# A change to a kernel

A Trainium2 kernel in raw Bass. Each change is traced through the code before it is run; then its result is given, and at the end why.

## The inputs

From the reference program:

~~~python
kernel_name = 'mk_audio_tower_d1_tok_audfeat1024_r4_37e0f7'
~~~

The reference program's inputs, by name, type and shape:

~~~text
x: float32 [32, 375, 256]
L0_tok_h0: float32 [8]
L0_attn_W_qkv: float32 [768, 256]
L0_ffn_w1: float32 [256, 1024]
L0_ffn_b1: float32 [1024]
L0_ffn_w2: float32 [1024, 256]
L0_ffn_b2: float32 [256]
~~~

## The kernel

This version passes the check below. Parts that the changes do not touch are left out, as marked.

~~~python
from contextlib import ExitStack
import numpy as np
import concourse.bass as bass
from concourse import mybir
F32 = mybir.dt.float32
F32R = mybir.dt.float32r
I32 = mybir.dt.int32
ALU = mybir.AluOpType
ACT = mybir.ActivationFunctionType
AX = mybir.AxisListType
P = 128
TAPS = 8
BLOCKS, BLOCK, LANE = 4, 25, 32
PACK = BLOCKS * BLOCK
GROUP = 4
COLS = GROUP * PACK
QUANT = 256.0
SEG = 64
ROUND_Q = 1.5 * 2.0 ** 23 / QUANT
ONE_PART = 15.9
class Group:
    def __init__(self, pairs, rest):
        self.rest = rest
        self.par = rest % 2
        self.pairs = pairs
        self.n = 2 * pairs + rest
        self.half = pairs + rest // 2
    def __add__(self, d):
        return Group(self.pairs, self.rest + d)
def after(eng, sem, count):
    if not isinstance(count, int) or count > 0:
        eng.wait_ge(sem, count)
def audio_layer(nc, x, h0, w_qkv, w1, b1, w2, b2, out):
    B, N, D = x.shape
    NOUT = out.shape[1]
    FF = w1.shape[1]
    DC, FC = D // P, FF // P
    HALF = FC // 2
    NG = B // GROUP
    SCALE = float(D) ** -0.5
    EPS = 1e-5
# ... lines 42 to 45 left out
    MID = 2 * BLOCK + TAPS - 2
# ... lines 47 to 51 left out
    SECOND = band_at[2] + x_rows[3]
    BAND = SECOND + LANE
# ... lines 54 to 56 left out
    with ExitStack() as ctx:
        def sb(name, shape, dt=F32):
            return ctx.enter_context(nc.sbuf_tensor(name, shape, dt))
        def sem(name):
            return ctx.enter_context(nc.semaphore(name))
# ... lines 62 to 64 left out
        qk_h, qk_l = sb("qk_h", [P, DC, D], F32R), sb("qk_l", [P, DC, D], F32R)
        wv_h, wv_l = sb("wv_h", [P, DC, D], F32R), sb("wv_l", [P, DC, D], F32R)
        w1_h, w1_l = sb("w1_h", [P, DC, FF], F32R), sb("w1_l", [P, DC, FF], F32R)
        w2_h, w2_l = sb("w2_h", [P, FC, D], F32R), sb("w2_l", [P, FC, D], F32R)
        b1_s = sb("b1_s", [FC, P])
        b1_q = sb("b1_q", [P, FC])
        b2_s = sb("b2_s", [1, D])
        b2_h, b2_l = sb("b2_h", [1, D], F32R), sb("b2_l", [1, D], F32R)
        ones = sb("ones", [1, P], F32R)
        eps = sb("eps", [P, GROUP])
        minus_half = sb("minus_half", [P, GROUP])
        minus_one = sb("minus_one", [P, GROUP])
        next_seg = sb("next_seg", [P, 1])
        round_q = sb("round_q", [P, 1])
        column = sb("column", [P, 2], F32R)
# ... lines 80 to 86 left out
        vareps = sb("vareps", [P, 2, GROUP])
        rstd = sb("rstd", [P, 2, GROUP])
        shift = sb("shift", [P, GROUP])
        xn = sb("xn", [P, 2, GROUP, D])
        x1_h, x1_l = sb("x1_h", [P, DC, COLS], F32R), sb("x1_l", [P, DC, COLS], F32R)
        x2_h, x2_l = sb("x2_h", [P, DC, COLS], F32R), sb("x2_l", [P, DC, COLS], F32R)
        t_h, t_l = sb("t_h", [P, DC, GROUP * P], F32R), sb("t_l", [P, DC, GROUP * P], F32R)
        vs = sb("vs", [PACK, GROUP, D])
        top = sb("top", [P, GROUP])
        minus_top = sb("minus_top", [P, GROUP])
        probs = sb("probs", [P, GROUP, PACK])
        rowsum = sb("rowsum", [P, GROUP])
        rinv = sb("rinv", [P, GROUP])
# ... lines 100 to 105 left out
        gl_h, gl_l = sb("gl_h", [P, FC, GROUP * P], F32R), sb("gl_l", [P, FC, GROUP * P], F32R)
        rounded = sb("rounded", [P, GROUP, D])
        o = sb("o", [P, 2, GROUP, D])
        def raw(tile, chunks, n):
            return tile[:, :, :, :].bitcast(F32).rearrange("p q c n -> p (q c n)")[:, 0:chunks * n].rearrange(
                "p (c n) -> p c n", c=chunks)
# ... lines 112 to 117 left out
        psA = ctx.enter_context(nc.psum_tensor("psA", [P, GROUP, D], F32))
        psB = ctx.enter_context(nc.psum_tensor("psB", [P, 2, 512], F32))
        psC = ctx.enter_context(nc.psum_tensor("psC", [P, 2, 512], F32))
        psH = ctx.enter_context(nc.psum_tensor("psH", [P, 2, 512], F32))
        tokens_B = psB[:, :, :].rearrange("p a (b d) -> p (a b) d", d=D)
        banks = [psB[:, 0, 0:D], psB[:, 1, 0:D], psA[:, 0, :], psA[:, 2, :]]
        banked = [psB[:, :, 0:D], psA[:, :, :].rearrange("p (a b) d -> p a b d", b=2)[:, :, 0, :]]
        def packed(ap):
            return ap.rearrange("p c (k l) -> p (c k) l", l=LANE)[:, :, 0:BLOCK]
        cleared = sem("cleared"); consts = sem("consts"); small_in = sem("small_in"); h0_in = sem("h0_in")
        qkv_in = sem("qkv_in"); w1_in = sem("w1_in"); w2_in = sem("w2_in"); offsets_made = sem("offsets_made")
        taps_placed = sem("taps_placed"); bands_made = sem("bands_made"); lowpass_mm = sem("lowpass_mm")
        lowpass_made = sem("lowpass_made"); qk_mm = sem("qk_mm"); wv_mm = sem("wv_mm")
        qk_split = sem("qk_split"); wv_split = sem("wv_split"); w1_split = sem("w1_split"); b_made = sem("b_made")
        w2_split = sem("w2_split"); w1_squared = sem("w1_squared"); norms_mm = sem("norms_mm")
        bound_done = sem("bound_done"); large_ready = sem("large_ready")
        b1_mm = sem("b1_mm"); b1_made = sem("b1_made")
        x_in = sem("x_in"); conv_done = sem("conv_done"); y_ready = sem("y_ready")
        bn_done, moments_ready, vareps_done, rstd_ready, xn_ready, xt_done, xh_ready, xl_ready = (
            [sem(f"{what}_{n}") for n in (1, 2)] for what in (
                "bn_done", "moments_ready", "vareps_done", "rstd_ready", "xn_ready", "xt_done", "xh_ready", "xl_ready"))
        shift_made = sem("shift_made"); t_done = sem("t_done"); v_done = sem("v_done"); th_ready = sem("th_ready"); tl_ready = sem("tl_ready")
        v_ready = sem("v_ready"); s_done = sem("s_done"); top_done = sem("top_done"); mtop_ready = sem("mtop_ready")
        p_ready = sem("p_ready"); rinv_ready = sem("rinv_ready"); pt_done = sem("pt_done"); pt_ready = sem("pt_ready")
        pv_done = sem("pv_done"); h1_ready = sem("h1_ready")
        h_done = sem("h_done"); k_ready = sem("k_ready"); seg_ready = sem("seg_ready"); gelu_done = sem("gelu_done")
        rest_done = sem("rest_done"); part_done = sem("part_done"); slope_done = sem("slope_done"); line_done = sem("line_done")
        m_ready = sem("m_ready"); g_ready = sem("g_ready"); fo_done = sem("fo_done"); q_ready = sem("q_ready"); held = sem("held")
        fin_ready = sem("fin_ready"); o_free = [sem("o_free_0"), sem("o_free_1")]
        block = ctx.enter_context(nc.Block())
        def run(eng, iteration):
            def straight(i):
                iteration(Group(0, i), *(0 <= i + d < NG for d in (2, 1, 0, -1)))
            for i in (-2, -1, 0):
                straight(i)
            with eng.Fori(0, (NG - 3) // 2) as r:
                iteration(Group(r, 1), True, True, True, True)
                iteration(Group(r, 2), True, True, True, True)
            for i in range(1 + (NG - 3) // 2 * 2, NG + 1):
                straight(i)
        @block.sync
        def _(sp):
            def load(f):
                after(sp, conv_done, f.n)
                for j in range(BLOCKS):
                    sp.dma_start(xs[0:x_rows[j], j, :, :],
                                 x_v[f.n, x_row[j]:x_row[j] + x_rows[j], :, :]).then_inc(x_in, 16)
            def store(e):
                sp.wait_ge(fin_ready, 2 * e.n + 2)
                for j in range(BLOCKS):
                    sp.dma_start(out_v[e.n, BLOCK * j:BLOCK * j + out_rows[j], :, :],
                                 o[LANE * j:LANE * j + out_rows[j], e.par, :, :]).then_inc(o_free[e.par], 16)
            for par in range(2):
                sp.sem_inc(o_free[par], 1)
            sp.dma_start(taps[:, :], h0.partition_broadcast(MID)).then_inc(h0_in, 16)
            load(Group(0, 0))
            sp.dma_start(wqkv_raw, w_qkv.rearrange("(c p) d -> p c d", p=P)).then_inc(qkv_in, 16)
            sp.dma_start(b1_s[:, :], b1.rearrange("(c p) -> c p", p=P)).then_inc(small_in, 16)
            sp.dma_start(b1_row[:, :], b1.rearrange("(a f) -> a f", a=1)).then_inc(small_in, 16)
            sp.dma_start(b2_s[:, :], b2.rearrange("(a d) -> a d", a=1)).then_inc(small_in, 16)
            sp.dma_start(w1_raw, w1.rearrange("(c p) f -> p c f", p=P)).then_inc(w1_in, 16)
            sp.dma_start(w2_raw, w2.rearrange("(c p) d -> p c d", p=P)).then_inc(w2_in, 16)
            def iteration(k, loads, stores):
                if loads:
                    load(k + 3)
                if stores:
                    store(k + -1)
# ... lines 185 to 191 left out
            for par in range(2):
                sp.wait_ge(o_free[par], 16 * BLOCKS * (NG // 2) + 1)
        @block.gpsimd
        def _(pool):
            nc.gpsimd.memset(ident[:, :], 0.0).then_inc(cleared, 1)
            for v, j in enumerate(band_of):
                nc.gpsimd.iota(offset[:, band_at[v]:band_at[v] + x_rows[j]], [[1, x_rows[j]]],
                               base=x_row[j] - in0[j], channel_multiplier=-2,
                               allow_small_or_imprecise_dtypes=True)
            nc.gpsimd.iota(offset[:, SECOND:BAND], [[-2, LANE]], base=0, channel_multiplier=1,
                           allow_small_or_imprecise_dtypes=True).then_inc(cleared, 1)
            pool.wait_ge(cleared, 2)
            nc.gpsimd.affine_select(out=ident[:, :], in_=ident[:, :], compare_op=ALU.not_equal, fill=1.0,
                                    base=0, pattern=[[-1, P]], channel_multiplier=1).then_inc(consts, 1)
            nc.gpsimd.affine_select(out=offset[:, 0:x_rows[0]], in_=offset[:, 0:x_rows[0]],
                                    compare_op=ALU.is_ge, fill=-1.0, base=mid0[0],
# ... lines 208 to 211 left out
            nc.gpsimd.affine_select(out=offset[:, SECOND:BAND], in_=offset[:, SECOND:BAND],
                                    compare_op=ALU.is_ge, fill=-1.0, base=BLOCK - 1,
                                    pattern=[[-1, LANE]], channel_multiplier=0).then_inc(offsets_made, 1)
            nc.gpsimd.memset(eps[:, :], EPS)
            nc.gpsimd.memset(minus_one[:, :], -1.0)
            nc.gpsimd.memset(minus_half[:, :], -0.5).then_inc(consts, 1)
            pool.wait_ge(consts, 2)
            for tile in (t_h, t_l, gl_h, gl_l):
                last = nc.gpsimd.memset(tile[:, :, :].bitcast(F32), 0.0)
            last.then_inc(cleared, 1)
            def inverse_std(g, n):
                pool.wait_ge(moments_ready[n], g.n + 1)
                after(pool, xn_ready[n], g.n)
                nc.gpsimd.tensor_tensor(vareps[:, n, :], moments[:, n, :, 1], eps[:, :],
                                        ALU.add).then_inc(vareps_done[n], 1)
                if n == 0:
                    nc.gpsimd.tensor_tensor(shift[:, :], moments[:, n, :, 0], minus_one[:, :],
                                            ALU.mult).then_inc(shift_made, 1)
                pool.wait_ge(vareps_done[n], g.n + 1)
                nc.gpsimd.tensor_tensor(rstd[:, n, :], vareps[:, n, :], minus_half[:, :],
                                        ALU.pow).then_inc(rstd_ready[n], 1)
                if n == 0:
                    pool.wait_ge(shift_made, 2 * g.n + 1)
                    pool.wait_ge(rstd_ready[n], g.n + 1)
                    nc.gpsimd.tensor_tensor(shift[:, :], shift[:, :], rstd[:, n, :],
                                            ALU.mult).then_inc(shift_made, 1)
            def hold(f):
                pool.wait_ge(h1_ready, f.n + 1)
                pool.wait_ge(o_free[f.par], 16 * BLOCKS * f.half + 1)
                pool.nop(nofuse=True)
                nc.gpsimd.tensor_copy(o[:, f.par, :, :], h1[:, f.par, :, :]).then_inc(held, 1)
            def iteration(k, pre, attn, up, down):
                if pre:
                    inverse_std(k + 2, 0)
                if attn:
                    inverse_std(k + 1, 1)
                    hold(k + 1)
            run(pool, iteration)
        @block.scalar
        def _(act):
            def copy(dst, src, scale=1.0):
                return nc.scalar.activation(dst, src, ACT.Copy, scale=scale)
# ... lines 254 to 258 left out
            def weights():
                act.wait_ge(qk_mm, 1)
                copy(qk_h[:, :, :], psB[:, :, 0:D]).then_inc(qk_split, 1)
                act.wait_ge(wv_mm, 1)
                copy(wv_h[:, :, :], psH[:, 0, :].rearrange("p (c d) -> p c d", c=DC)).then_inc(wv_split, 1)
                act.wait_ge(b1_mm, 1)
                copy(b1_q[:, :], psH[:, 1, 0:FC], QUANT).then_inc(b1_made, 1)
            def ff_weights():
                act.wait_ge(w1_in, 16)
                act.wait_ge(cleared, 3)
                nc.scalar.activation(w1_sq, w1_raw, ACT.Square).then_inc(w1_squared, 1)
                copy(w1_h[:, :, :], w1_raw).then_inc(w1_split, 1)
                act.wait_ge(w2_in, 16)
                copy(w2_h[:, :, :], w2_raw).then_inc(w2_split, 1)
            def activation_size():
                act.wait_ge(w1_split, 2)
                act.wait_ge(w2_split, 2)
                act.wait_ge(norms_mm, 1)
                act.wait_ge(b1_made, 1)
                act.wait_ge(cleared, 3)
                act.wait_ge(large_ready, 1)
                return act.value_load(large[0:1, 0:1], min_val=0, max_val=1)
            def copy_y(n):
                act.wait_ge(conv_done, n.n + 1)
                after(act, h1_ready, n.n - 1)
                copy(y[:, n.par, :, :], psA[:, :, :]).then_inc(y_ready, 1)
            def normalize(g, n, src):
                act.wait_ge(shift_made, 2 * g.n + 2)
                after(act, xt_done[n], g.n)
                for b in range(GROUP):
                    last = nc.scalar.activation(xn[:, n, b, :], src[:, b, :], ACT.Identity,
                                                scale=rstd[:, n, b:b + 1], bias=shift[:, b:b + 1])
                last.then_inc(xn_ready[n], 1)
            def split_x(g, n, dst, src):
                act.wait_ge(xt_done[n], g.n + 1)
                if n == 0:
                    after(act, s_done, g.n)
                else:
                    after(act, h_done, FC * g.n)
                copy(dst[:, :, :].rearrange("p c (k l) -> p (c k) l", l=BLOCK), packed(src)).then_inc(xh_ready[n], 1)
            def split_t(f):
                act.wait_ge(t_done, f.n + 1)
                copy(t_h[:, :, :].rearrange("p c (k l) -> p c k l", l=LANE)[:, :, :, 0:BLOCK],
                     psC[:, :, 0:COLS].rearrange("p c (k l) -> p c k l", l=BLOCK)).then_inc(th_ready, 1)
            def copy_v(f):
                act.wait_ge(v_done, f.n + 1)
                after(act, pv_done, f.n)
                copy(vs[:, :, :], tokens_B[0:PACK, :, :]).then_inc(v_ready, 1)
            def load_exp():
                nc.scalar.activation(exp_used[:, :], round_q[0:1, 0:1], ACT.Exp, scale=0.0)
            def softmax(f):
                act.wait_ge(mtop_ready, f.n + 1)
                after(act, pt_done, f.n)
                after(act, rinv_ready, f.n)
                for b in range(GROUP):
                    last = nc.scalar.activation(probs[:, b, 0:NOUT], psC[:, 0, b * P:b * P + NOUT], ACT.Exp,
                                                bias=minus_top[:, b:b + 1], scale=SCALE,
                                                accum_out=rowsum[:, b:b + 1])
                last.then_inc(p_ready, 1)
            def copy_p(f):
                act.wait_ge(pt_done, f.n + 1)
                after(act, pv_done, f.n)
                copy(probs_t[:, :, :], psC[0:NOUT, 1, :].rearrange("p (b n) -> p b n", b=GROUP)).then_inc(pt_ready, 1)
            def quantize(k, c):
                q = c // HALF
                act.wait_ge(h_done, FC * k.n + c + 1)
                if c % HALF == 0:
                    after(act, g_ready, 2 * k.n + q - 1)
                nc.scalar.activation(kq[:, q, c % HALF, :], psH[:, c % 2, 0:COLS], ACT.Identity,
                                     bias=b1_q[:, c:c + 1], scale=QUANT).then_inc(k_ready, 1)
            def gelu_starts(k, q):
                act.wait_ge(seg_ready, 2 * k.n + q + 1)
                nc.scalar.activation(g0[:, q, :, :], seg[:, q, :, :], ACT.Gelu, scale=1.0 / QUANT)
            def gelu_ends(k, q):
                nc.scalar.activation(g1[:, q, :, :], seg[:, q, :, :], ACT.Gelu, bias=next_seg[:, 0:1],
                                     scale=1.0 / QUANT).then_inc(gelu_done, 1)
            def unquantize(k, q, large_act):
                with act.If(large_act < 1):
                    act.wait_ge(m_ready, 2 * k.n + q + 1)
                    copy(gl_h[:, q * HALF:(q + 1) * HALF, :].rearrange("p c (k l) -> p (c k) l", l=LANE)[:, :, 0:BLOCK],
                         kq[:, q, :, :].rearrange("p c (k l) -> p (c k) l", l=BLOCK), 1.0 / QUANT).then_inc(g_ready, 1)
            def round_out(e, p, last=False):
                act.wait_ge(fo_done, GROUP * e.n + 2 * p + 2)
                if last:
                    act.wait_ge(fin_ready, 2 * e.n)
                src = banked[p] if last else tokens_B[:, 2 * p:2 * p + 2, :]
                nc.scalar.activation(rounded[:, 2 * p:2 * p + 2, :], src,
                                     ACT.Identity, bias=round_q[:, 0:1]).then_inc(q_ready, 1)
            large_act = [None]
            def iteration(k, pre, attn, up, down):
                n, f, e = k + 2, k + 1, k + -1
                first = k.n if isinstance(k.n, int) else None
                if attn:
                    split_t(f)
                    copy_v(f)
                if up:
                    quantize(k, 0)
                    quantize(k, 1)
                if up and not attn:
                    quantize(k, 2)
# ... lines 359 to 389 left out
                    quantize(k, 4)
                    quantize(k, 5)
                if first == -2:
                    weights()
                    ff_weights()
                if pre:
                    split_x(n, 0, x1_h, psB[:, :, :])
                if up and attn:
                    quantize(k, 6)
                    quantize(k, 7)
                if attn:
                    split_x(f, 1, x2_h, psC[:, :, :])
                if up and attn:
                    gelu_starts(k, 1)
                    gelu_ends(k, 1)
                if up:
                    unquantize(k, 0, large_act[0])
                if first == -1:
# ... lines 408 to 410 left out
        def _(dve):
            nc.vector.memset(ones[:, :].bitcast(F32), 1.0)
            nc.vector.memset(column[:, :].bitcast(F32), 1.0)
            nc.vector.memset(next_seg[:, :], SEG / QUANT)
            nc.vector.memset(round_q[:, :], ROUND_Q).then_inc(b_made, 1)
            dve.wait_ge(h0_in, 16)
            dve.wait_ge(offsets_made, 1)
# ... lines 418 to 422 left out
            nc.vector.tensor_reduce(bands[:, :], placed[:, :, :].rearrange("p s n -> p n s"), AX.X,
                                    ALU.add).then_inc(bands_made, 1)
            def split_lo(lo, src, hi):
                return nc.vector.tensor_tensor(lo, src, hi, ALU.subtract)
            def weights():
                dve.wait_ge(qk_split, 1)
                split_lo(qk_l[:, :, :], psB[:, :, 0:D], qk_h[:, :, :].bitcast(F32)).then_inc(qk_split, 1)
                dve.wait_ge(wv_split, 1)
                split_lo(wv_l[:, :, :], psH[:, 0, :].rearrange("p (c d) -> p c d", c=DC),
                         wv_h[:, :, :].bitcast(F32)).then_inc(wv_split, 1)
            def ff_weights():
                dve.wait_ge(small_in, 48)
                nc.vector.tensor_copy(b2_h[:, :], b2_s[:, :]).then_inc(b_made, 1)
                dve.wait_ge(b_made, 2)
                split_lo(b2_l[:, :], b2_s[:, :], b2_h[:, :].bitcast(F32)).then_inc(b_made, 1)
                dve.wait_ge(w1_split, 1)
                split_lo(w1_l[:, :, :], w1_raw, w1_h[:, :, :].bitcast(F32)).then_inc(w1_split, 1)
                dve.wait_ge(w2_split, 1)
                split_lo(w2_l[:, :, :], w2_raw, w2_h[:, :, :].bitcast(F32)).then_inc(w2_split, 1)
            def size_up():
                dve.wait_ge(norms_mm, 1)
                nc.vector.tensor_reduce(bound[:, 0:1], psH[0:1, :, :], AX.XY, ALU.max)
                nc.vector.tensor_reduce(bound[:, 1:2], b1_row, AX.X, ALU.max,
                                        apply_absolute_value=True).then_inc(bound_done, 1)
                dve.wait_ge(bound_done, 1)
                nc.vector.tensor_scalar(bound[:, 2:3], bound[:, 1:2], -1.0, ONE_PART, ALU.mult,
                                        ALU.add).then_inc(bound_done, 1)
                dve.wait_ge(bound_done, 2)
                nc.vector.tensor_scalar(bound[:, 3:4], bound[:, 2:3], 0.0, bound[:, 2:3], ALU.max,
                                        ALU.mult).then_inc(bound_done, 1)
                dve.wait_ge(bound_done, 3)
                nc.vector.tensor_scalar(large[:, :], bound[:, 0:1], float(D), bound[:, 3:4], ALU.mult,
                                        ALU.is_ge).then_inc(large_ready, 1)
            def activation_size():
                dve.wait_ge(large_ready, 1)
                dve.wait_ge(cleared, 3)
                return dve.value_load(large[0:1, 0:1], min_val=0, max_val=1)
            def layer_norm(g, n, src):
                after(dve, moments_ready[n], g.n)
                for b in range(GROUP):
                    last = nc.vector.bn_stats(stats[:, n, b, :], src[:, b, :])
                last.then_inc(bn_done[n], 1)
                dve.wait_ge(bn_done[n], g.n + 1)
                after(dve, xn_ready[n], g.n)
                dve.nop(nofuse=True)
                for b in range(GROUP):
                    last = nc.vector.bn_aggr(moments[:, n, b, :], stats[:, n, b, :])
                last.then_inc(moments_ready[n], 1)
            def normalize(g, n, src):
                dve.wait_ge(rstd_ready[n], g.n + 1)
                after(dve, xt_done[n], g.n)
                for b in range(GROUP):
                    last = nc.vector.tensor_scalar(xn[:, n, b, :], src[:, b, :], moments[:, n, b, 0:1],
                                                   rstd[:, n, b:b + 1], ALU.subtract, ALU.mult)
                last.then_inc(xn_ready[n], 1)
            def split_x(g, n, lo, src, hi):
                dve.wait_ge(xh_ready[n], g.n + 1)
                split_lo(lo[:, :, :].rearrange("p c (k l) -> p (c k) l", l=BLOCK), packed(src),
                         hi[:, :, :].bitcast(F32).rearrange("p c (k l) -> p (c k) l", l=BLOCK)).then_inc(xl_ready[n], 1)
            def split_t(f):
                dve.wait_ge(th_ready, f.n + 1)
                split_lo(t_l[:, :, :].rearrange("p c (k l) -> p c k l", l=LANE)[:, :, :, 0:BLOCK],
                         psC[:, :, 0:COLS].rearrange("p c (k l) -> p c k l", l=BLOCK),
                         t_h[:, :, :].bitcast(F32).rearrange("p c (k l) -> p c k l", l=LANE)[:, :, :, 0:BLOCK]
                         ).then_inc(tl_ready, 1)
            def row_tops(f):
                dve.wait_ge(s_done, f.n + 1)
                after(dve, mtop_ready, f.n)
                nc.vector.tensor_reduce(top[:, :], psC[:, 0, :].rearrange("p (b n) -> p b n", b=GROUP)[:, :, 0:NOUT],
                                        AX.X, ALU.max).then_inc(top_done, 1)
                dve.wait_ge(top_done, f.n + 1)
                after(dve, p_ready, f.n)
                nc.vector.tensor_scalar(minus_top[:, :], top[:, :], -SCALE, None, ALU.mult).then_inc(mtop_ready, 1)
            def inverse_sums(f):
                dve.wait_ge(p_ready, f.n + 1)
                after(dve, h1_ready, f.n)
                nc.vector.reciprocal(rinv[:, :], rowsum[:, :]).then_inc(rinv_ready, 1)
            def residual(f):
                dve.wait_ge(rinv_ready, f.n + 1)
                dve.wait_ge(pv_done, f.n + 1)
                after(dve, held, f.n - 1)
                for b in range(GROUP):
                    last = nc.vector.scalar_tensor_tensor(out=h1[:, f.par, b, :], in0=psA[:, b, :],
                                                          scalar=rinv[:, b:b + 1], in1=y[:, f.par, b, :],
                                                          op0=ALU.mult, op1=ALU.add)
                last.then_inc(h1_ready, 1)
            def segments(k, q):
                dve.wait_ge(k_ready, FC * k.n + (q + 1) * HALF)
                nc.vector.tensor_scalar(seg[:, q, :, :], kq[:, q, :, :], -SEG, None,
                                        ALU.bitwise_and).then_inc(seg_ready, 1)
                dve.wait_ge(seg_ready, 2 * k.n + q + 1)
                nc.vector.tensor_scalar(kq[:, q, :, :], kq[:, q, :, :], SEG - 1, None,
                                        ALU.bitwise_and).then_inc(rest_done, 1)
            def slopes(k, q):
                dve.wait_ge(gelu_done, 2 * k.n + q + 1)
                nc.vector.tensor_tensor(g1[:, q, :, :], g1[:, q, :, :], g0[:, q, :, :],
                                        ALU.subtract).then_inc(slope_done, 1)
            def rises(k, q):
                dve.wait_ge(rest_done, 2 * k.n + q + 1)
                dve.wait_ge(slope_done, 2 * k.n + q + 1)
                nc.vector.scalar_tensor_tensor(out=g1[:, q, :, :], in0=kq[:, q, :, :], scalar=QUANT / SEG,
                                               in1=g1[:, q, :, :], op0=ALU.mult, op1=ALU.mult).then_inc(line_done, 1)
            def lines(k, q):
                dve.wait_ge(line_done, 2 * k.n + q + 1)
                nc.vector.scalar_tensor_tensor(out=kq[:, q, :, :], in0=g0[:, q, :, :], scalar=QUANT,
                                               in1=g1[:, q, :, :], op0=ALU.mult, op1=ALU.add).then_inc(m_ready, 1)
            def two_parts(k, q, large_dve):
                def half(gl):
                    return gl[:, q * HALF:(q + 1) * HALF, :].rearrange("p c (k l) -> p (c k) l", l=LANE)[:, :, 0:BLOCK]
                quanta = kq[:, q, :, :].rearrange("p c (k l) -> p (c k) l", l=BLOCK)
                with dve.If(large_dve > 0):
                    dve.wait_ge(m_ready, 2 * k.n + q + 1)
                    nc.vector.tensor_scalar(half(gl_h), quanta, 1.0 / QUANT, None, ALU.mult).then_inc(part_done, 1)
                    dve.wait_ge(part_done, 2 * k.n + q + 1)
                    nc.vector.scalar_tensor_tensor(out=half(gl_l), in0=quanta, scalar=1.0 / QUANT,
                                                   in1=half(gl_h).bitcast(F32), op0=ALU.mult,
                                                   op1=ALU.subtract).then_inc(g_ready, 1)
            def finish(e, p):
                dve.wait_ge(q_ready, 2 * e.n + p + 1)
                dve.wait_ge(held, e.n + 1)
                two = slice(2 * p, 2 * p + 2)
                nc.vector.scalar_tensor_tensor(out=o[:, e.par, two, :], in0=rounded[:, two, :], scalar=-ROUND_Q,
                                               in1=o[:, e.par, two, :], op0=ALU.add,
                                               op1=ALU.add).then_inc(fin_ready, 1)
            large_dve = [None]
            def iteration(k, pre, attn, up, down):
                n, f, e = k + 2, k + 1, k + -1
                first = k.n if isinstance(k.n, int) else None
                if down:
                    slopes(e, 1)
                if attn:
                    split_t(f)
                if first == -1:
                    size_up()
                if down:
                    rises(e, 1)
                    lines(e, 1)
                if attn:
                    row_tops(f)
                if down:
                    two_parts(e, 1, large_dve[0])
                if pre:
                    dve.wait_ge(y_ready, n.n + 1)
                    layer_norm(n, 0, y[:, n.par, :, :])
                if up:
                    segments(k, 0)
                if attn:
                    inverse_sums(f)
                    residual(f)
                    dve.wait_ge(h1_ready, f.n + 1)
                    layer_norm(f, 1, h1[:, f.par, :, :])
                if up:
                    slopes(k, 0)
                if up and not attn:
                    segments(k, 1)
                if attn:
                    normalize(f, 1, h1[:, f.par, :, :])
                if up:
                    rises(k, 0)
                    lines(k, 0)
                    two_parts(k, 0, large_dve[0])
                if first == -2:
                    weights()
                if pre:
                    split_x(n, 0, x1_l, psB[:, :, :], x1_h)
                if up and attn:
                    segments(k, 1)
                if attn:
                    split_x(f, 1, x2_l, psC[:, :, :], x2_h)
                if down and not up:
                    finish(e + -1, 0)
                    finish(e + -1, 1)
                if down and (attn or not up):
                    finish(e, 0)
                    finish(e, 1)
                if first == -2:
                    ff_weights()
                if first == -1:
                    large_dve[0] = activation_size()
            run(dve, iteration)
        @block.tensor
        def _(pe):
# ... lines 605 to 611 left out
            def weights():
                pe.wait_ge(qkv_in, 16)
                pe.wait_ge(consts, 1)
                for d in range(DC):
                    for c in range(DC):
                        last = nc.tensor.matmul(psB[:, d, 0:D], wqkv_raw[:, c, d * P:(d + 1) * P],
                                                wqkv_raw[:, DC + c, :], start=(c == 0), stop=(c == DC - 1))
                last.then_inc(qk_mm, 1)
                for d in range(DC):
                    for c in range(DC):
                        last = nc.tensor.transpose(psH[:, 0, d * D + c * P:d * D + (c + 1) * P],
                                                   wqkv_raw[:, 2 * DC + c, d * P:(d + 1) * P], ident[:, :])
                last.then_inc(wv_mm, 1)
                pe.wait_ge(small_in, 48)
                nc.tensor.transpose(psH[:, 1, 0:FC], b1_s[:, :], ident[0:FC, 0:FC]).then_inc(b1_mm, 1)
            def column_norms():
                pe.wait_ge(w1_squared, 1)
                pe.wait_ge(b1_made, 1)
                pe.wait_ge(wv_split, 2)
                for n in range(2):
                    for c in range(DC):
                        last = nc.tensor.matmul(psH[0:2, n, :], column[:, :], w1_sq[:, c, n * 512:(n + 1) * 512],
                                                start=(c == 0), stop=(c == DC - 1))
                last.then_inc(norms_mm, 1)
            def three_pass(dst, lhs, rhs):
                terms = [(c, a, b) for c in range(DC) for a, b in ((0, 0), (0, 1), (1, 0))]
                for n, (c, a, b) in enumerate(terms):
                    last = nc.tensor.matmul(dst, lhs(a, c), rhs(b, c), start=(n == 0), stop=(n == len(terms) - 1))
                return last
            x1, x2, t = (x1_h, x1_l), (x2_h, x2_l), (t_h, t_l)
            qk, wv, w1s = (qk_h, qk_l), (wv_h, wv_l), (w1_h, w1_l)
            def low_pass(n):
                pe.wait_ge(x_in, 16 * BLOCKS * (n.n + 1))
                after(pe, h1_ready, n.n - 1)
                for b in range(0, GROUP, 2):
                    for j in range(BLOCKS):
                        K = x_rows[j]
                        last = nc.tensor.matmul(psA[LANE * j:LANE * (j + 1), b:b + 2, :],
                                                lowpass[0:K, variant[j], :], xs[0:K, j, b:b + 2, :],
                                                start=True, stop=True)
                last.then_inc(conv_done, 1)
            def transposes(g, n, dst):
                pe.wait_ge(xn_ready[n], g.n + 1)
                for b in range(GROUP):
                    for d in range(DC):
                        last = nc.tensor.transpose(dst[:, d, b * P:(b + 1) * P], xn[:, n, b, d * P:(d + 1) * P],
                                                   ident[:, :])
                last.then_inc(xt_done[n], 1)
            def values(f):
                for b in range(GROUP):
                    last = three_pass(tokens_B[0:PACK, b, :], lambda a, c: x1[a][:, c, b * PACK:(b + 1) * PACK],
                                      lambda a, c: wv[a][:, c, :])
                last.then_inc(v_done, 1)
            def queries(f):
                after(pe, xl_ready[1], f.n)
                for d in range(DC):
                    last = three_pass(psC[:, d, 0:COLS], lambda a, c: qk[a][:, c, d * P:(d + 1) * P],
                                      lambda a, c: x1[a][:, c, :])
                last.then_inc(t_done, 1)
            def scores(f):
                pe.wait_ge(tl_ready, f.n + 1)
                for b in range(GROUP):
                    last = three_pass(psC[:, 0, b * P:b * P + PACK], lambda a, c: t[a][:, c, b * P:(b + 1) * P],
                                      lambda a, c: x1[a][:, c, b * PACK:(b + 1) * PACK])
                last.then_inc(s_done, 1)
            def transpose_p(f):
                pe.wait_ge(p_ready, f.n + 1)
                for b in range(GROUP):
                    last = nc.tensor.transpose(psC[0:NOUT, 1, b * P:(b + 1) * P], probs[:, b, 0:NOUT], ident[:, :])
                last.then_inc(pt_done, 1)
            def attend(f, y_read):
                pe.wait_ge(pt_ready, f.n + 1)
                pe.wait_ge(v_ready, f.n + 1)
                pe.wait_ge(y_ready, y_read)
                for b in range(GROUP):
                    last = nc.tensor.matmul(psA[:, b, :], probs_t[:, b, :], vs[0:NOUT, b, :], start=True, stop=True)
                last.then_inc(pv_done, 1)
            def up_chunk(k, c):
                if c == 0:
                    pe.wait_ge(xl_ready[1], k.n + 1)
                after(pe, k_ready, FC * k.n + c - 1)
                three_pass(psH[:, c % 2, 0:COLS], lambda a, d: w1s[a][:, d, c * P:(c + 1) * P],
                           lambda a, d: x2[a][:, d, :]).then_inc(h_done, 1)
            def down_half(dst, b, q, large_pe):
                for c in range(q * HALF, (q + 1) * HALF):
                    for w in (w2_h, w2_l):
                        nc.tensor.matmul(dst, gl_h[:, c, b * P:(b + 1) * P], w[:, c, :],
                                         start=(c == 0 and w is w2_h), stop=False)
                with pe.If(large_pe > 0):
                    for c in range(q * HALF, (q + 1) * HALF):
                        nc.tensor.matmul(dst, gl_l[:, c, b * P:(b + 1) * P], w2_h[:, c, :], start=False, stop=False)
                if q == 1:
                    nc.tensor.matmul(dst, ones[:, :], b2_h[:, :], start=False, stop=False)
                    nc.tensor.matmul(dst, ones[:, :], b2_l[:, :], start=False, stop=True).then_inc(fo_done, 1)
            def down_seq(e, b, v_read, large_pe):
                if b == 0:
                    pe.wait_ge(g_ready, 2 * e.n + 2)
                    if v_read is not None:
                        pe.wait_ge(v_ready, v_read)
                    else:
                        after(pe, q_ready, 2 * e.n)
                for q in range(2):
                    down_half(tokens_B[:, b, :], b, q, large_pe)
            def drain(e, large_pe):
                pe.wait_ge(h1_ready, NG)
                pe.wait_ge(q_ready, 2 * e.n)
                for q in range(2):
                    pe.wait_ge(g_ready, 2 * e.n + q + 1)
                    for b in range(GROUP):
                        down_half(banks[b], b, q, large_pe)
            large_pe = [None]
            def iteration(k, pre, attn, up, down):
                n, f, e = k + 2, k + 1, k + -1
                v_read = f.n + 1 if attn else None
                first = k.n if isinstance(k.n, int) else None
                if attn:
                    if first == -1:
                        pe.wait_ge(qk_split, 2)
                        pe.wait_ge(wv_split, 2)
                        pe.wait_ge(cleared, 3)
                    pe.wait_ge(xl_ready[0], f.n + 1)
                    if first == -1:
                        queries(f)
                        values(f)
                        column_norms()
                    else:
                        values(f)
                        queries(f)
                if up:
                    if first == 0:
                        pe.wait_ge(w1_split, 2)
                        pe.wait_ge(w2_split, 2)
                        pe.wait_ge(b_made, 3)
                        pe.wait_ge(large_ready, 1)
                        large_pe[0] = pe.value_load(large[0:1, 0:1], min_val=0, max_val=1)
# ... lines 747 to 790 left out
_INS = ["x", "L0_tok_h0", "L0_attn_W_qkv", "L0_ffn_w1", "L0_ffn_b1", "L0_ffn_w2", "L0_ffn_b2"]
_OUT = (32, 99, 256)
def kernel(**inputs):
# ... lines 794 to 799 left out
    for name in _INS:
        a = _np.ascontiguousarray(inputs[name])
        arrays[f"in_{name}"] = a
        args.append(nc.dram_tensor(f"in_{name}", a.shape, _mybir.dt.from_np(a.dtype), kind="ExternalInput").ap())
    args.append(nc.dram_tensor("out_0", _OUT, _mybir.dt.float32, kind="ExternalOutput").ap())
# ... lines 805 to 808 left out
~~~

## The check

Each version is built for the chip and then run in the instruction-level simulator with its race detector on. The run must end, and the outputs must be finite and agree with the reference within bounds. A version can fail by a data race, a semaphore race, a deadlock, NaN or inf, wrong values, a read of memory that it has not written, or a refusal by the build. The simulator fills memory that was never written with NaN and refuses most reads of bytes that still belong to an earlier tile.

## Change 1, to the kernel above

~~~diff
--- before.py
+++ after.py
@@ -68,9 +68,11 @@
         w2_h, w2_l = sb("w2_h", [P, FC, D], F32R), sb("w2_l", [P, FC, D], F32R)
         b1_s = sb("b1_s", [FC, P])
         b1_q = sb("b1_q", [P, FC])
-        b2_s = sb("b2_s", [1, D])
-        b2_h, b2_l = sb("b2_h", [1, D], F32R), sb("b2_l", [1, D], F32R)
-        ones = sb("ones", [1, P], F32R)
+        b2_s = sb("b2_s", [2, D])
+        b2_h = sb("b2_h", [2, D], F32R)
+        b2_parts = sb("b2_parts", [2, D], F32R)
+        minus_row = sb("minus_row", [2, 1])
+        ones = sb("ones", [2, P], F32R)
         eps = sb("eps", [P, GROUP])
         minus_half = sb("minus_half", [P, GROUP])
         minus_one = sb("minus_one", [P, GROUP])
@@ -90,7 +92,8 @@
         xn = sb("xn", [P, 2, GROUP, D])
         x1_h, x1_l = sb("x1_h", [P, DC, COLS], F32R), sb("x1_l", [P, DC, COLS], F32R)
         x2_h, x2_l = sb("x2_h", [P, DC, COLS], F32R), sb("x2_l", [P, DC, COLS], F32R)
-        t_h, t_l = sb("t_h", [P, DC, GROUP * P], F32R), sb("t_l", [P, DC, GROUP * P], F32R)
+        x1 = sb("x1", [P, DC, COLS])
+        t = sb("t", [P, DC, GROUP * P])
         vs = sb("vs", [PACK, GROUP, D])
         top = sb("top", [P, GROUP])
         minus_top = sb("minus_top", [P, GROUP])
@@ -133,10 +136,10 @@
         bound_done = sem("bound_done"); large_ready = sem("large_ready")
         b1_mm = sem("b1_mm"); b1_made = sem("b1_made")
         x_in = sem("x_in"); conv_done = sem("conv_done"); y_ready = sem("y_ready")
-        bn_done, moments_ready, vareps_done, rstd_ready, xn_ready, xt_done, xh_ready, xl_ready = (
+        bn_done, moments_ready, vareps_done, rstd_ready, xn_ready, xt_done = (
             [sem(f"{what}_{n}") for n in (1, 2)] for what in (
-                "bn_done", "moments_ready", "vareps_done", "rstd_ready", "xn_ready", "xt_done", "xh_ready", "xl_ready"))
-        shift_made = sem("shift_made"); t_done = sem("t_done"); v_done = sem("v_done"); th_ready = sem("th_ready"); tl_ready = sem("tl_ready")
+                "bn_done", "moments_ready", "vareps_done", "rstd_ready", "xn_ready", "xt_done"))
+        shift_made = sem("shift_made"); t_done = sem("t_done"); v_done = sem("v_done"); x1_ready = sem("x1_ready"); x1l_ready = sem("x1l_ready"); x2h_ready = sem("x2h_ready"); x2l_ready = sem("x2l_ready"); t_ready = sem("t_ready")
         v_ready = sem("v_ready"); s_done = sem("s_done"); top_done = sem("top_done"); mtop_ready = sem("mtop_ready")
         p_ready = sem("p_ready"); rinv_ready = sem("rinv_ready"); pt_done = sem("pt_done"); pt_ready = sem("pt_ready")
         pv_done = sem("pv_done"); h1_ready = sem("h1_ready")
@@ -174,7 +177,7 @@
             sp.dma_start(wqkv_raw, w_qkv.rearrange("(c p) d -> p c d", p=P)).then_inc(qkv_in, 16)
             sp.dma_start(b1_s[:, :], b1.rearrange("(c p) -> c p", p=P)).then_inc(small_in, 16)
             sp.dma_start(b1_row[:, :], b1.rearrange("(a f) -> a f", a=1)).then_inc(small_in, 16)
-            sp.dma_start(b2_s[:, :], b2.rearrange("(a d) -> a d", a=1)).then_inc(small_in, 16)
+            sp.dma_start(b2_s[:, :], b2.partition_broadcast(2)).then_inc(small_in, 16)
             sp.dma_start(w1_raw, w1.rearrange("(c p) f -> p c f", p=P)).then_inc(w1_in, 16)
             sp.dma_start(w2_raw, w2.rearrange("(c p) d -> p c d", p=P)).then_inc(w2_in, 16)
             def iteration(k, loads, stores):
@@ -198,6 +201,8 @@
                 nc.gpsimd.iota(offset[:, band_at[v]:band_at[v] + x_rows[j]], [[1, x_rows[j]]],
                                base=x_row[j] - in0[j], channel_multiplier=-2,
                                allow_small_or_imprecise_dtypes=True)
+            nc.gpsimd.iota(minus_row[:, :], [[0, 1]], base=0, channel_multiplier=-1,
+                           allow_small_or_imprecise_dtypes=True)
             nc.gpsimd.iota(offset[:, SECOND:BAND], [[-2, LANE]], base=0, channel_multiplier=1,
                            allow_small_or_imprecise_dtypes=True).then_inc(cleared, 1)
             pool.wait_ge(cleared, 2)
@@ -216,7 +221,7 @@
             nc.gpsimd.memset(minus_one[:, :], -1.0)
             nc.gpsimd.memset(minus_half[:, :], -0.5).then_inc(consts, 1)
             pool.wait_ge(consts, 2)
-            for tile in (t_h, t_l, gl_h, gl_l):
+            for tile in (t, gl_h, gl_l):
                 last = nc.gpsimd.memset(tile[:, :, :].bitcast(F32), 0.0)
             last.then_inc(cleared, 1)
             def inverse_std(g, n):
@@ -289,17 +294,19 @@
                     last = nc.scalar.activation(xn[:, n, b, :], src[:, b, :], ACT.Identity,
                                                 scale=rstd[:, n, b:b + 1], bias=shift[:, b:b + 1])
                 last.then_inc(xn_ready[n], 1)
-            def split_x(g, n, dst, src):
-                act.wait_ge(xt_done[n], g.n + 1)
-                if n == 0:
-                    after(act, s_done, g.n)
-                else:
-                    after(act, h_done, FC * g.n)
-                copy(dst[:, :, :].rearrange("p c (k l) -> p (c k) l", l=BLOCK), packed(src)).then_inc(xh_ready[n], 1)
-            def split_t(f):
+            def split_x1(n):
+                act.wait_ge(xt_done[0], n.n + 1)
+                after(act, s_done, n.n)
+                copy(x1_h[:, :, :].rearrange("p c (k l) -> p (c k) l", l=BLOCK), packed(psB[:, :, :]))
+                copy(x1[:, :, :].rearrange("p c (k l) -> p (c k) l", l=BLOCK), packed(psB[:, :, :])).then_inc(x1_ready, 1)
+            def split_x2(f):
+                act.wait_ge(xt_done[1], f.n + 1)
+                after(act, h_done, FC * f.n)
+                copy(x2_h[:, :, :].rearrange("p c (k l) -> p (c k) l", l=BLOCK), packed(psC[:, :, :])).then_inc(x2h_ready, 1)
+            def copy_t(f):
                 act.wait_ge(t_done, f.n + 1)
-                copy(t_h[:, :, :].rearrange("p c (k l) -> p c k l", l=LANE)[:, :, :, 0:BLOCK],
-                     psC[:, :, 0:COLS].rearrange("p c (k l) -> p c k l", l=BLOCK)).then_inc(th_ready, 1)
+                copy(t[:, :, :].rearrange("p c (k l) -> p c k l", l=LANE)[:, :, :, 0:BLOCK],
+                     psC[:, :, 0:COLS].rearrange("p c (k l) -> p c k l", l=BLOCK)).then_inc(t_ready, 1)
             def copy_v(f):
                 act.wait_ge(v_done, f.n + 1)
                 after(act, pv_done, f.n)
@@ -349,7 +356,7 @@
                 n, f, e = k + 2, k + 1, k + -1
                 first = k.n if isinstance(k.n, int) else None
                 if attn:
-                    split_t(f)
+                    copy_t(f)
                     copy_v(f)
                 if up:
                     quantize(k, 0)
@@ -393,12 +400,12 @@
                     weights()
                     ff_weights()
                 if pre:
-                    split_x(n, 0, x1_h, psB[:, :, :])
+                    split_x1(n)
                 if up and attn:
                     quantize(k, 6)
                     quantize(k, 7)
                 if attn:
-                    split_x(f, 1, x2_h, psC[:, :, :])
+                    split_x2(f)
                 if up and attn:
                     gelu_starts(k, 1)
                     gelu_ends(k, 1)
@@ -434,7 +441,8 @@
                 dve.wait_ge(small_in, 48)
                 nc.vector.tensor_copy(b2_h[:, :], b2_s[:, :]).then_inc(b_made, 1)
                 dve.wait_ge(b_made, 2)
-                split_lo(b2_l[:, :], b2_s[:, :], b2_h[:, :].bitcast(F32)).then_inc(b_made, 1)
+                nc.vector.scalar_tensor_tensor(out=b2_parts[:, :], in0=b2_h[:, :].bitcast(F32), scalar=minus_row[:, 0:1],
+                                               in1=b2_s[:, :], op0=ALU.mult, op1=ALU.add).then_inc(b_made, 1)
                 dve.wait_ge(w1_split, 1)
                 split_lo(w1_l[:, :, :], w1_raw, w1_h[:, :, :].bitcast(F32)).then_inc(w1_split, 1)
                 dve.wait_ge(w2_split, 1)
@@ -475,16 +483,13 @@
                     last = nc.vector.tensor_scalar(xn[:, n, b, :], src[:, b, :], moments[:, n, b, 0:1],
                                                    rstd[:, n, b:b + 1], ALU.subtract, ALU.mult)
                 last.then_inc(xn_ready[n], 1)
-            def split_x(g, n, lo, src, hi):
-                dve.wait_ge(xh_ready[n], g.n + 1)
-                split_lo(lo[:, :, :].rearrange("p c (k l) -> p (c k) l", l=BLOCK), packed(src),
-                         hi[:, :, :].bitcast(F32).rearrange("p c (k l) -> p (c k) l", l=BLOCK)).then_inc(xl_ready[n], 1)
-            def split_t(f):
-                dve.wait_ge(th_ready, f.n + 1)
-                split_lo(t_l[:, :, :].rearrange("p c (k l) -> p c k l", l=LANE)[:, :, :, 0:BLOCK],
-                         psC[:, :, 0:COLS].rearrange("p c (k l) -> p c k l", l=BLOCK),
-                         t_h[:, :, :].bitcast(F32).rearrange("p c (k l) -> p c k l", l=LANE)[:, :, :, 0:BLOCK]
-                         ).then_inc(tl_ready, 1)
+            def split_x1(n):
+                dve.wait_ge(x1_ready, n.n + 1)
+                split_lo(x1_l[:, :, :], x1[:, :, :], x1_h[:, :, :].bitcast(F32)).then_inc(x1l_ready, 1)
+            def split_x2(f):
+                dve.wait_ge(x2h_ready, f.n + 1)
+                split_lo(x2_l[:, :, :].rearrange("p c (k l) -> p (c k) l", l=BLOCK), packed(psC[:, :, :]),
+                         x2_h[:, :, :].bitcast(F32).rearrange("p c (k l) -> p (c k) l", l=BLOCK)).then_inc(x2l_ready, 1)
             def row_tops(f):
                 dve.wait_ge(s_done, f.n + 1)
                 after(dve, mtop_ready, f.n)
@@ -550,8 +555,6 @@
                 first = k.n if isinstance(k.n, int) else None
                 if down:
                     slopes(e, 1)
-                if attn:
-                    split_t(f)
                 if first == -1:
                     size_up()
                 if down:
@@ -584,11 +587,11 @@
                 if first == -2:
                     weights()
                 if pre:
-                    split_x(n, 0, x1_l, psB[:, :, :], x1_h)
+                    split_x1(n)
                 if up and attn:
                     segments(k, 1)
                 if attn:
-                    split_x(f, 1, x2_l, psC[:, :, :], x2_h)
+                    split_x2(f)
                 if down and not up:
                     finish(e + -1, 0)
                     finish(e + -1, 1)
@@ -638,7 +641,7 @@
                 for n, (c, a, b) in enumerate(terms):
                     last = nc.tensor.matmul(dst, lhs(a, c), rhs(b, c), start=(n == 0), stop=(n == len(terms) - 1))
                 return last
-            x1, x2, t = (x1_h, x1_l), (x2_h, x2_l), (t_h, t_l)
+            x1_parts, x2_parts = (x1_h, x1_l), (x2_h, x2_l)
             qk, wv, w1s = (qk_h, qk_l), (wv_h, wv_l), (w1_h, w1_l)
             def low_pass(n):
                 pe.wait_ge(x_in, 16 * BLOCKS * (n.n + 1))
@@ -659,20 +662,21 @@
                 last.then_inc(xt_done[n], 1)
             def values(f):
                 for b in range(GROUP):
-                    last = three_pass(tokens_B[0:PACK, b, :], lambda a, c: x1[a][:, c, b * PACK:(b + 1) * PACK],
+                    last = three_pass(tokens_B[0:PACK, b, :], lambda a, c: x1_parts[a][:, c, b * PACK:(b + 1) * PACK],
                                       lambda a, c: wv[a][:, c, :])
                 last.then_inc(v_done, 1)
             def queries(f):
-                after(pe, xl_ready[1], f.n)
+                after(pe, x2l_ready, f.n)
                 for d in range(DC):
                     last = three_pass(psC[:, d, 0:COLS], lambda a, c: qk[a][:, c, d * P:(d + 1) * P],
-                                      lambda a, c: x1[a][:, c, :])
+                                      lambda a, c: x1_parts[a][:, c, :])
                 last.then_inc(t_done, 1)
             def scores(f):
-                pe.wait_ge(tl_ready, f.n + 1)
-                for b in range(GROUP):
-                    last = three_pass(psC[:, 0, b * P:b * P + PACK], lambda a, c: t[a][:, c, b * P:(b + 1) * P],
-                                      lambda a, c: x1[a][:, c, b * PACK:(b + 1) * PACK])
+                pe.wait_ge(t_ready, f.n + 1)
+                for b in range(GROUP):
+                    for c in range(DC):
+                        last = nc.tensor.matmul(psC[:, 0, b * P:b * P + PACK], t[:, c, b * P:(b + 1) * P],
+                                                x1[:, c, b * PACK:(b + 1) * PACK], start=(c == 0), stop=(c == DC - 1))
                 last.then_inc(s_done, 1)
             def transpose_p(f):
                 pe.wait_ge(p_ready, f.n + 1)
@@ -688,10 +692,10 @@
                 last.then_inc(pv_done, 1)
             def up_chunk(k, c):
                 if c == 0:
-                    pe.wait_ge(xl_ready[1], k.n + 1)
+                    pe.wait_ge(x2l_ready, k.n + 1)
                 after(pe, k_ready, FC * k.n + c - 1)
                 three_pass(psH[:, c % 2, 0:COLS], lambda a, d: w1s[a][:, d, c * P:(c + 1) * P],
-                           lambda a, d: x2[a][:, d, :]).then_inc(h_done, 1)
+                           lambda a, d: x2_parts[a][:, d, :]).then_inc(h_done, 1)
             def down_half(dst, b, q, large_pe):
                 for c in range(q * HALF, (q + 1) * HALF):
                     for w in (w2_h, w2_l):
@@ -701,8 +705,7 @@
                     for c in range(q * HALF, (q + 1) * HALF):
                         nc.tensor.matmul(dst, gl_l[:, c, b * P:(b + 1) * P], w2_h[:, c, :], start=False, stop=False)
                 if q == 1:
-                    nc.tensor.matmul(dst, ones[:, :], b2_h[:, :], start=False, stop=False)
-                    nc.tensor.matmul(dst, ones[:, :], b2_l[:, :], start=False, stop=True).then_inc(fo_done, 1)
+                    nc.tensor.matmul(dst, ones[:, :], b2_parts[:, :], start=False, stop=True).then_inc(fo_done, 1)
             def down_seq(e, b, v_read, large_pe):
                 if b == 0:
                     pe.wait_ge(g_ready, 2 * e.n + 2)
@@ -729,7 +732,7 @@
                         pe.wait_ge(qk_split, 2)
                         pe.wait_ge(wv_split, 2)
                         pe.wait_ge(cleared, 3)
-                    pe.wait_ge(xl_ready[0], f.n + 1)
+                    pe.wait_ge(x1l_ready, f.n + 1)
                     if first == -1:
                         queries(f)
                         values(f)
~~~

### Trace

1. Hunks in order.
 - Tiles: `b2_s`, `b2_h`, `ones` grow to 2 partitions; `b2_l` becomes `b2_parts` [2, D]; `minus_row` [2, 1] is new.
 - `t_h`, `t_l` go; F32 `x1` [P, DC, COLS] and `t` [P, DC, GROUP*P] come.
 - Semaphores: `xh_ready`, `xl_ready`, `th_ready`, `tl_ready` (6) become `x1_ready`, `x1l_ready`, `x2h_ready`, `x2l_ready`, `t_ready` (5).
 - SP: `b2_s` load is a 2-partition broadcast.
 - Pool: iota into `minus_row`; clear loop over `(t, gl_h, gl_l)`.
 - ACT: `split_x1` makes two copies of psB; `split_x2` keeps its form; `copy_t` makes one copy of psC; the calls follow.
 - DVE: `b2_parts` by `scalar_tensor_tensor`; `split_x1` subtracts in SBUF; `split_x2` reads psC; `split_t` goes, with its call.
 - PE: names `x1_parts`, `x2_parts`; `scores` becomes F32 with DC passes; waits renamed; one bias matmul over 2 rows.

2. Space and names. With D=256, DC=2, COLS=400, 2×4096 bytes of t pieces are replaced by 3200 + 4096, and `minus_row` is small. The per-partition total falls. The PE block formerly bound local `x1, x2, t`; it now binds `x1_parts, x2_parts`, so `scores` finds the outer tiles. The printed lines keep no use of a removed name. Parts of `iteration` and `kernel` are left out, so their unseen lines carry no weight here.

3. Is `b2_s` row 1 written before it is read? `b2.partition_broadcast(2)` fills [2, D], the form already used for `h0`. Three small loads still give 3×16 = 48, and DVE has `dve.wait_ge(small_in, 48)` ahead of `tensor_copy(b2_h, b2_s)`. The wait is for the full total of all three, which the Trainium skill's DMA page requires. Closed.

4. `minus_row` values: base 0, multiplier -1, one column, so row 0 is 0 and row 1 is -1. Row 0 of `b2_parts` is 0·b2_h + b2, rounded on the F32R write to the high part. Row 1 is -b2_h + b2, the low part. `ones` is memset over both rows, as the memset covers `ones[:, :]`. The K=2 matmul yields b2_h + b2_l, the sum of the former two matmuls. The operands are SBUF tiles starting at partition 0, the scalar is [2, 1] with as many partitions, and the output dtype rounds for the F32R matmul.

5. Who orders `minus_row` for DVE? The iota carries no increment. The next iota on Pool increments `cleared`, Pool waits `cleared` 2, and the last affine_select increments `offsets_made`. DVE passed `dve.wait_ge(offsets_made, 1)` in its opening lines, long before `ff_weights`. The Trainium skill's GPSIMD page warns that consecutive Pool instructions are no barrier between cores, so does the warning bite? Each core takes its instructions in turn, and an instruction completes only when all eight cores signal; a later completion therefore implies the earlier iota has finished on its core. `minus_row` is not read by Pool. The chain holds.

6. `b_made`: memsets give 1, `tensor_copy` 2, the new instruction 3. DVE waits 2 before reading `b2_h`; PE waits 3 at first == 0. `fo_done` is still incremented once per token tile, on the single remaining matmul with `stop=True`; GROUP per group matches `round_out`. The start flag remains on c == 0 with `w2_h`, so the accumulation in the bank is unchanged.

7. `cleared`: ident memset 1, the SECOND iota 2, the final clear 3. `t` is cleared before the last memset. ACT writes `t` only after `t_done`, and PE reaches `queries` after `cleared` 3 at first == -1. So zeros in columns 25..31 of each 32-lane survive and no write collides. `scores` reads all 128 stationary columns; 100 come from `copy_t` and 28 from the clear. No NaN there.

8. `split_x1`, first trip (n=0): `xt_done[0]` ≥ 1, `after` with 0 is skipped, copy to `x1_h`, copy to `x1` with `x1_ready` 1. Does `x1_ready` cover the first copy? ScalarE is a strict FIFO per the Trainium skill, with its copies streaming in order, and the semaphore sits on the second copy, an engine instruction. DVE then reads both tiles and sets `x1l_ready` 1. PE waits `x1l_ready` f.n+1 = 1 for f=0. The `x1` values are exact F32 from PSUM, so `x1_l` equals the former difference. The layouts agree: both are [P, DC, COLS].

9. Middle trip, n=5: ACT waits `s_done` ≥ 5, so scores for 0..4 have finished; `values` and `queries` of 4 precede them on PE, and matmuls complete in program order. Hence `x1_h`, `x1` and, through `x1_ready`, `x1_l` are free. The DVE reads of group 4 ended before PE passed `x1l_ready` 5. Last group n=NG-1=7 behaves alike, with `s_done` ≥ 7.

10. psB: may PE's `values` overwrite while a reader is active? PE needs `x1l_ready`, which follows `x1_ready`, which follows both ACT reads. DVE no longer reads psB for this, so no same-bank overlap of ACT and DVE arises from the split.

11. `t` and psC: `copy_t` waits `t_done` f.n+1; `scores` waits `t_ready` f.n+1 before overwriting bank 0, so ACT has finished reading. Overwriting `t` for f needs scores f-1 finished; those precede `queries(f)` on PE. `queries(f)` waits `x2l_ready` f.n, so DVE finished reading psC for group f-1. x2 overwrite keeps `after(act, h_done, FC * f.n)`, and DVE follows through `x2h_ready`.

12. F32 `scores`: both operands are F32, K=128, output 100 columns at offset b·128, ending at 484 of 512 in one bank. Start on c=0, stop on c=1, groups in sequence and each finished before the next. Full F32 is at least as accurate as three passes.

13. Removed DVE wait on `th_ready`: what else leaned on it? Next come `size_up`, gated by `norms_mm` (PE issues it after queries), then `rises` and `lines`, gated by `slope_done`, `rest_done`, `line_done` and touching g1 and kq. Then `row_tops` waits `s_done` f.n+1, which implies `t_done`. The gl_h write in `two_parts` comes after `row_tops`, so PE's earlier down reads remain ordered. With attn false the old wait was absent too.

14. Deadlock: does a new wait point backward? PE `x1l_ready` needs DVE `split_x1`, at the former position; ACT `copy_t` is where `split_t` was; DVE only loses a wait. The cycle test adds no edge beyond the old ones.

15. Weighing: no fault emerged. The riskiest new access is DVE's read of `minus_row`, closed by `dve.wait_ge(offsets_made, 1)`; next is the PE read of `x1`, closed by `pe.wait_ge(x1l_ready, f.n + 1)`. The forecast is that the version passes.

Verdict before the run: it passes the check (chance of passing: 88 in 100).

### Result

The version passed the check.

## Why change 1 passed

A near version failed with a data race:

~~~text
PsumBankConflict: PSUM bank conflict (core 0): DVE READ(psB) and the earlier Activation READ(psB) both use PSUM bank 2, partitions 0-31, and nothing orders them: the earlier instruction is Activation instruction #16 and engine DVE is only synchronized with Activation instructions through #15.
Prior Instruction I-402 : ACT Activation out=[dt.float32@x1_set:[[800, 128], [1, 800]]] in=[dt.float32@psB_set:[[1024, 128], [32, 32], [1, 25]], 0, 1, 0] func=ActivationFunctionType.Copy  update:S[x1_ready]++1
[cut]
~~~

From that version to this one (the hunks that bear on the fault; 3 others are left out):

~~~diff
--- before.py
+++ after.py
@@ -295,13 +295,13 @@
                                                 scale=rstd[:, n, b:b + 1], bias=shift[:, b:b + 1])
                 last.then_inc(xn_ready[n], 1)
-            def split_x(g, n, dst, src):
-                act.wait_ge(xt_done[n], g.n + 1)
-                if n == 0:
-                    after(act, s_done, g.n)
-                else:
-                    after(act, h_done, FC * g.n)
-                copy(dst[:, :, :].rearrange("p c (k l) -> p (c k) l", l=BLOCK), packed(src)).then_inc(xh_ready[n], 1)
-            def copy_x1(n):
+            def split_x1(n):
+                act.wait_ge(xt_done[0], n.n + 1)
+                after(act, s_done, n.n)
+                copy(x1_h[:, :, :].rearrange("p c (k l) -> p (c k) l", l=BLOCK), packed(psB[:, :, :]))
                 copy(x1[:, :, :].rearrange("p c (k l) -> p (c k) l", l=BLOCK), packed(psB[:, :, :])).then_inc(x1_ready, 1)
+            def split_x2(f):
+                act.wait_ge(xt_done[1], f.n + 1)
+                after(act, h_done, FC * f.n)
+                copy(x2_h[:, :, :].rearrange("p c (k l) -> p (c k) l", l=BLOCK), packed(psC[:, :, :])).then_inc(x2h_ready, 1)
             def copy_t(f):
                 act.wait_ge(t_done, f.n + 1)
@@ -401,11 +401,10 @@
                     ff_weights()
                 if pre:
-                    split_x(n, 0, x1_h, psB[:, :, :])
-                    copy_x1(n)
+                    split_x1(n)
                 if up and attn:
                     quantize(k, 6)
                     quantize(k, 7)
                 if attn:
-                    split_x(f, 1, x2_h, psC[:, :, :])
+                    split_x2(f)
                 if up and attn:
                     gelu_starts(k, 1)
@@ -485,8 +484,11 @@
                                                    rstd[:, n, b:b + 1], ALU.subtract, ALU.mult)
                 last.then_inc(xn_ready[n], 1)
-            def split_x(g, n, lo, src, hi):
-                dve.wait_ge(xh_ready[n], g.n + 1)
-                split_lo(lo[:, :, :].rearrange("p c (k l) -> p (c k) l", l=BLOCK), packed(src),
-                         hi[:, :, :].bitcast(F32).rearrange("p c (k l) -> p (c k) l", l=BLOCK)).then_inc(xl_ready[n], 1)
+            def split_x1(n):
+                dve.wait_ge(x1_ready, n.n + 1)
+                split_lo(x1_l[:, :, :], x1[:, :, :], x1_h[:, :, :].bitcast(F32)).then_inc(x1l_ready, 1)
+            def split_x2(f):
+                dve.wait_ge(x2h_ready, f.n + 1)
+                split_lo(x2_l[:, :, :].rearrange("p c (k l) -> p (c k) l", l=BLOCK), packed(psC[:, :, :]),
+                         x2_h[:, :, :].bitcast(F32).rearrange("p c (k l) -> p (c k) l", l=BLOCK)).then_inc(x2l_ready, 1)
             def row_tops(f):
                 dve.wait_ge(s_done, f.n + 1)
@@ -586,9 +588,9 @@
                     weights()
                 if pre:
-                    split_x(n, 0, x1_l, psB[:, :, :], x1_h)
+                    split_x1(n)
                 if up and attn:
                     segments(k, 1)
                 if attn:
-                    split_x(f, 1, x2_l, psC[:, :, :], x2_h)
+                    split_x2(f)
                 if down and not up:
                     finish(e + -1, 0)
@@ -731,6 +733,5 @@
                         pe.wait_ge(wv_split, 2)
                         pe.wait_ge(cleared, 3)
-                    pe.wait_ge(xl_ready[0], f.n + 1)
-                    pe.wait_ge(x1_ready, f.n + 1)
+                    pe.wait_ge(x1l_ready, f.n + 1)
                     if first == -1:
                         queries(f)
~~~

The weak place was PSUM `psB`. ACT now reads it twice, for `x1_h` and for `x1`, and nothing may read the same bank and quadrant from another engine meanwhile.

The near version shows the danger. ACT `split_x` posted `xh_ready` on its first copy. DVE `split_x` waited only for that and read `packed(src)` from `psB`, while `copy_x1` could still be reading it. The message names ACT instruction #16 (I-402, the `x1` copy that updates `x1_ready`) and says DVE is synchronized only through #15.

Here both copies stand in one `split_x1`, and `x1_ready` is on the second. DVE waits with `dve.wait_ge(x1_ready, n.n + 1)`, then subtracts `x1_h` from SBUF `x1`, so it no longer reads `psB` for this split. PE waits for `x1l_ready`, which follows both copies and the subtraction, before `values` overwrites `psB`. In the kernel before the change ACT read `psB` once here, and `xh_ready` covered that read.

The rule comes from the message and from the Trainium skill's PSUM page, which agree: two engines must not access one bank and quadrant at once, reads against reads included.

The trace in hindsight. The forecast was right. Steps 8 and 10 decided it: `x1_ready` sits on the second copy, and "DVE no longer reads psB for this".

Step 14 is false in "DVE only loses a wait": DVE also swaps `xh_ready`, posted on the first copy, for `x1_ready`, posted on the added second one. That is a new edge, though it points forward.

Steps 9 and 11 rest on left-out lines for where PE issues `scores`. In the simulator the pass settles the `minus_row` doubt of step 5 and the deadlock doubt of step 14; neither is shown on a chip.

To carry over. When an engine gains a second read of a PSUM tile, check that each of those reads is ordered with the other engine's accesses, as here by a wait on the last of them, or that the other engine no longer touches that bank and quadrant, even where both only read.
